# A change to a kernel

A Trainium2 kernel in raw Bass. Each change is traced through the code before it is run; then its result is given, and at the end why.

## The inputs

The reference program's inputs, by name, type and shape:

~~~text
x: float32 [8, 256, 512]
cond_2048: float32 [8, 512]
L0_cond_W_emb: float32 [512, 1024]
L0_cond_b_emb: float32 [1024]
L0_cond_g_norm: float32 [512]
L0_cond_W_qkv: float32 [512, 1536]
L0_cond_g_q: float32 [32]
L0_cond_g_k: float32 [32]
L0_cond_W_out: float32 [512, 512]
L0_ffn_norm_w: float32 [512]
L0_ffn_gate_w: float32 [32, 512]
L0_ffn_w13: float32 [32, 512, 512]
L0_ffn_w2: float32 [32, 256, 512]
L0_ffn_shared_gate_w: float32 [512, 256]
L0_ffn_shared_up_w: float32 [512, 256]
L0_ffn_shared_down_w: float32 [256, 512]
~~~

## The kernel

This version passes the check below. Parts that the changes do not touch are left out, as marked.

~~~python
from contextlib import ExitStack
import concourse.bass as bass
from concourse import mybir
F32 = mybir.dt.float32
F32R = mybir.dt.float32r
I32 = mybir.dt.int32
U32 = mybir.dt.uint32
ALU = mybir.AluOpType
ACT = mybir.ActivationFunctionType
AX_X = mybir.AxisListType.X
P = 128
NB, SEQ, D = 8, 256, 512
KC = D // P
HEADS, DH = 16, 32
TPB = SEQ // P
NT = NB * TPB
NTOK = NB * SEQ
HPC = P // DH
HPU = 2
UNITS = HEADS // HPU
BLK = HPU * TPB
E, I, TOPK = 32, 256, 4
# ... lines 23 to 29 stand in the diff
OBUF = 4
FIRST, LAST, MID1, MID2 = range(OBUF)
PIECE = D
PIECES = WN // PIECE
PIECES1 = W1N // PIECE
# ... lines 35 to 63 left out
def wait(eng, sem, value):
    if isinstance(value, int) and value <= 0:
        return
    eng.wait_ge(sem, value)
def adaln_moe_kernel(nc, x, cond, W_emb, b_emb, g_norm, W_qkv, g_q, g_k, W_out, norm_w, gate_w, w13, w2,
# ... lines 69 to 75 stand in the diff
    eo_t = eo_d.rearrange("(t p) d -> t p d", p=P)
    with ExitStack() as ctx:
        def sb(name, shape, dt=F32):
            return ctx.enter_context(nc.sbuf_tensor(name, shape, dt))
        def pb(name, shape):
            return ctx.enter_context(nc.psum_tensor(name, shape, F32))
        def sem(name):
            return ctx.enter_context(nc.semaphore(name))
        x_all = sb("x_all", [P, NT, D])
        wbuf = sb("wbuf", [P, WBUF, WN])
# ... lines 86 to 94 left out
        nw = sb("nw", [P, D])
        gate_rows = sb("gate_rows", [E, D])
        gateT = sb("gateT", [P, KC, E])
# ... lines 98 to 104 stand in the diff
        xsq = sb("xsq", [P, D])
        ssx = sb("ssx", [P, 2])
        rsx = sb("rsx", [P, 2])
        sq = sb("sq", [P, D])
# ... lines 109 to 112 left out
        kq_sb = sb("kq_sb", [P, 2, D])
# ... lines 114 to 128 left out
        idxf = sb("idxf", [P, TPB, TOPK])
        wexp = sb("wexp", [P, NT, TOPK])
        wsum = sb("wsum", [P, NT])
        wrec = sb("wrec", [P, NT])
        w_all = sb("w_all", [P, NT, TOPK])
        onehot = sb("onehot", [P, TPB, TOPK, E])
        mask = sb("mask", [P, TPB, E])
        cum = sb("cum", [P, TPB, E])
        posk = sb("posk", [P, TPB, TOPK])
# ... lines 138 to 147 stand in the diff
        idx_cur = sb("idx_cur", [P, CH], I32)
        scat_cur = sb("scat_cur", [P, TPB, TOPK], I32)
        tok_cur = sb("tok_cur", [P, TPB], I32)
        xT_hi = sb("xT_hi", [P, KC, P], F32R)
        xT_lo = sb("xT_lo", [P, KC, P], F32R)
        sg = sb("sg", [P, I])
        hid = sb("hid", [P, I])
        hidT_hi = sb("hidT_hi", [P, IC, P], F32R)
        hidT_lo = sb("hidT_lo", [P, IC, P], F32R)
        rows_c = wbuf[:, :, :].rearrange("p a n -> p (a n)")[:, 0:2 * 4 * D].rearrange("p (a k n) -> p a k n", a=2, k=4)
# ... lines 158 to 160 left out
        with ExitStack() as first_use:
            wqkv = early("wqkv", [P, KC, 3 * D])
            wout = early("wout", [P, KC, D])
            qk_hat = early("qk_hat", [P, 4, D])
            qT = early("qT", [P, TPB, KC, P])
            kT = early("kT", [P, KC, TPB, P])
            xs = early("xs", [P, 2, D])
            xmT = early("xmT", [P, 2, KC, P])
            v_next = early("v_next", [P, TPB, D])
            v_sb = early("v_sb", [P, TPB, D])
# ... lines 171 to 177 stand in the diff
        psF = pb("psF", [P, D])
        psG1 = psS[:, 0, 0, :, :].rearrange("p a n -> p (a n)")
        psXT = psS[:, 0, 1, :, :].rearrange("p a (c n) -> p (a c) n", n=P)
        psG2 = psS[:, 1, 0, :, :].rearrange("p a n -> p (a n)")
        psHT = psS[:, 1, 1, 0, :].rearrange("p (c n) -> p c n", n=P)
        x_loaded = sem("x_loaded")
        emb_loaded, wemb_loaded, wqkv_loaded, wout_loaded = (sem(f"{n}_loaded") for n in ("emb", "wemb", "wqkv", "wout"))
        small_loaded, gate_loaded = sem("small_loaded"), sem("gate_loaded")
        zeros_set, ident_raw, consts_ready, table_cleared = sem("zeros_set"), sem("ident_raw"), sem("consts_ready"), sem("table_cleared")
        embT_ps, embT_sb, ss_ps, ss_added, mod_step, mod_ready = (sem(n) for n in ("embT_ps", "embT_sb", "ss_ps", "ss_added", "mod_step", "mod_ready"))
        gateT_ps, gateT_sb, wout_ready, gqk_step, nw_ready = (sem(n) for n in ("gateT_ps", "gateT_sb", "wout_ready", "gqk_step", "nw_ready"))
        xsq_done, rsx_done, xs_ready, xT_ps, xT_sb = (sem(n) for n in ("xsq_done", "rsx_done", "xs_ready", "xT_ps", "xT_sb"))
        kq_ps, kq_sq, kq_ss, kq_rs, kq_hat, v_ps, v_ready = (sem(n) for n in ("kq_ps", "kq_sq", "kq_ss", "kq_rs", "kq_hat", "v_ps", "v_ready"))
        kq_copied, h_copied, v_moved, qk_ps, qk_ready = (sem(n) for n in ("kq_copied", "h_copied", "v_moved", "qk_ps", "qk_ready"))
        scores_ready, max_ready, exp_done, sums_read = (sem(n) for n in ("scores_ready", "max_ready", "exp_done", "sums_read"))
        pT_ps, pT_sb0, pT_sb1, pv_done, probs_ready = (sem(n) for n in ("pT_ps", "pT_sb0", "pT_sb1", "pv_done", "probs_ready"))
        oT_ready, h_ps, hsq_done, rsh_done, xn_ready, h_added = (sem(n) for n in ("oT_ready", "h_ps", "hsq_done", "rsh_done", "xn_ready", "h_added"))
        nT_ps, nT_ready, rt_ps, lg_ready, xn_stored = (sem(n) for n in ("nT_ps", "nT_ready", "rt_ps", "lg_ready", "xn_stored"))
        top_done, rt_step, wexp_in, wexp_done, mask_ready, pos_ps, totals_ps, w_ready = (sem(n) for n in ("top_done", "rt_step", "wexp_in", "wexp_done", "mask_ready", "pos_ps", "totals_ps", "w_ready"))
        scat_ready, meta_ready, scattered, tab_loaded, tabf_ready, tabT_ps, idx_ready = (sem(n) for n in ("scat_ready", "meta_ready", "scattered", "tab_loaded", "tabf_ready", "tabT_ps", "idx_ready"))
        rows_in = [sem(f"rows_in{c}") for c in range(CH)]
        idx_copied, w_loaded = sem("idx_copied"), sem("w_loaded")
        xt_done, xTs_ready, g1_done, sg_ready, hid_ready, ht_done, hidT_ready, g2_done, orow_ready = (
            sem(n) for n in ("xt_done", "xTs_ready", "g1_done", "sg_ready", "hid_ready", "ht_done", "hidT_ready", "g2_done", "orow_ready"))
# ... lines 202 to 208 stand in the diff
        x_eps, h_eps, kq_eps = sem("x_eps"), sem("h_eps"), sem("kq_eps")
        w_hi, w_split, xhi_done, hhi_done = (sem(n) for n in ("w_hi", "w_split", "xhi_done", "hhi_done"))
        ws_loaded, eo_complete, gqk_ready, cum_ready, cum_next, slots_ready, cnt_step, w_step = (
            sem(n) for n in ("ws_loaded", "eo_complete", "gqk_ready", "cum_ready", "cum_next", "slots_ready", "cnt_step", "w_step"))
        block = ctx.enter_context(nc.Block())
        def batches(eng, body):
            body(0, True, False, False)
            with eng.Fori(1, NB - 2) as b:
                body(b, False, False, False)
# ... lines 218 to 227 stand in the diff
            return wbuf[:, f % WBUF, cols], wsplit[:, f % 2, cols], wsplit[:, f % 2, lows]
        HI_PIECES = (range(0, 3), range(3, 4), range(4, PIECES))
        LO_PIECES = (range(0, 2), range(2, 4), range(4, PIECES))
        NO_PIECES = ((), (), ())
# ... lines 232 to 234 left out
        def _(sp):
            sp.dma_start(x_all[:, 0:TPB, :], x_t[0:TPB].rearrange("t p d -> p t d")).then_inc(x_loaded, 16)
# ... lines 237 to 240 left out
            for b in range(1, NB):
                sp.wait_ge(x_loaded, 16 * b)
                sp.dma_start(x_all[:, TPB * b:TPB * (b + 1), :],
                             x_t[TPB * b:TPB * (b + 1)].rearrange("t p d -> p t d")).then_inc(x_loaded, 16)
            def load_expert(e):
                dst = wbuf[:, (e + 1) % WBUF, :]
                sp.dma_start(dst[:, 0:W1N].rearrange("p (k n) -> p k n", k=KC),
                             w13[e].rearrange("(k p) n -> p k n", p=P)).then_inc(w_loaded, 16)
# ... lines 249 to 264 stand in the diff
            with sp.Fori(0, NB) as b:
                for t in range(TPB):
                    sp.wait_ge(xn_ready, TPB * b + t + 1)
                    sp.dma_start(xn_t[TPB * b + t], xn[:, t, :]).then_inc(xn_stored, 16)
                    sp.wait_ge(xn_stored, 16 * (TPB * b + t + 1))
                    sp.sem_inc(xn_free, 1)
            sp.wait_ge(w_split, PIECES)
            sp.wait_ge(w_loaded, 64)
            load_expert(2)
# ... lines 274 to 326 stand in the diff
            def pool_wait(sem, value):
                wait(pool, sem, value)
                if not isinstance(value, int):
                    pool.sem_inc(pool_passed, 1)
            pool.memset(zeros_i[:, :], 0).then_inc(zeros_set, 1)
# ... lines 332 to 338 stand in the diff
            pool_wait(ident_raw, 5)
            pool.affine_select(out=ident[:, :], in_=ident[:, :], compare_op=ALU.not_equal, fill=1.0, base=0,
                               pattern=[[-1, P]], channel_multiplier=1).then_inc(consts_ready, 1)
            pool.affine_select(out=tri[:, :], in_=ones[:, :], compare_op=ALU.is_ge, fill=0.0, base=-1,
                               pattern=[[1, P]], channel_multiplier=-1).then_inc(consts_ready, 1)
# ... lines 344 to 381 left out
            def shared_rows(j):
                for c in range(CH):
                    if not (isinstance(j, int) and j == 0):
                        pool_wait(xt_done, (j - 1) * CH + c + 1)
                    pool.dma_start(xrows[:, c, :], xn_t[j * CH + c]).then_inc(rows_in[c], 16)
# ... lines 387 to 395 left out
            def body(b, first, last, before_last):
# ... lines 397 to 399 left out
                for u in range(UNITS):
# ... lines 401 to 407 left out
                    if last and u == 0:
                        pool_wait(v_ready, NT)
                        pool_wait(xn_stored, 16 * CH)
                        shared_rows(0)
            batches(pool, body)
            for t in range(TPB):
                product_rs("op", NB - 1, t)
            scatter(NB - 1)
# ... lines 416 to 434 stand in the diff
                    pool.indirect_dma_start(
                        out=xrows[:, c, :], out_offset=None, in_=xn_d,
                        in_offset=bass.IndirectOffsetOnAxis(ap=idx_cur[:, c:c + 1], axis=0)).then_inc(rows_in[c], 16)
                rows(0)
                rows(1)
                with pool.If(more_steps > 1):
                    rows(2)
                    with pool.If(more_steps > 2):
# ... lines 443 to 447 left out
            pool_wait(idx_ready, 1)
            pool_wait(meta_ready, 1)
            gather(0)
# ... lines 451 to 456 stand in the diff
                pool.tensor_copy(slot_cur[:, a, :], slot_i[:, tile, :]).then_inc(slot_copied, 1)
                pool_wait(slot_copied, tile + 1)
                for k in range(TOPK):
                    pool.indirect_dma_start(
                        out=rows_c[:, a, k, :], out_offset=None, in_=eo_d,
                        in_offset=bass.IndirectOffsetOnAxis(ap=slot_cur[:, a, k:k + 1], axis=0)).then_inc(rows_c_in[a], 16)
# ... lines 463 to 468 left out
        def _(pe):
# ... lines 470 to 496 left out
            def small(task, b, u, in_loop=True):
# ... lines 498 to 513 left out
                if kind == "pos":
                    wait(pe, cum_ready, b + off + 1)
                    dst = psP[:, bank, 0, 0:TPB * E]
# ... lines 517 to 559 left out
            before = []
            for kind, _, t in BIG[2:]:
                big((kind, 0, t), 0, before)
                before = [copy_of(kind, 0, t)]
# ... lines 564 to 566 left out
            def body(b, first, last, before_last):
                def transposed_probs(u):
# ... lines 569 to 574 left out
                    for kind, bb, t in held:
# ... lines 576 to 578 left out
                        done = {"xT": xT_sb, "nT": nT_ready, "qk": qk_ready, "rt": lg_ready}[kind]
# ... lines 580 to 621 left out
            pe.wait_ge(lg_ready, NT)
            pe.matmul(psP[:, 0, 0, 0:E], ones[:, :], cum[:, TPB - 1, :], start=True, stop=False)
            pe.matmul(psP[:, 0, 0, 0:E], ones[:, :], mask[:, TPB - 1, :], start=False, stop=True).then_inc(totals_ps, 1)
            def split_parts(x_hi, x_lo, base, n):
                for c in range(n):
                    hi, lo = slice(base + c * D, base + (c + 1) * D), slice(WN + base + c * D, WN + base + (c + 1) * D)
# ... lines 628 to 630 left out
            def step_gate_up(k, w):
                wait(pe, xTs_ready, k + 1)
# ... lines 633 to 640 stand in the diff
                    return
                wait(pe, hidT_ready, k + 1)
                wait(pe, orow_ready, k)
                for hT, cols, start, stop in split_parts(hidT_hi, hidT_lo, W1N, IC):
                    mm = pe.matmul(psG2, hT, w[:, cols], start=start, stop=stop)
                mm.then_inc(g2_done, 1)
            def step_hidden(k):
                wait(pe, hid_ready, k + 1)
                transposes(psHT, hid[:, :], k=IC).then_inc(ht_done, 1)
            def rest(k, k_before, rows, w_before, w_wait=None):
                if rows is not None:
                    step_rows(*rows)
                if w_wait is not None:
                    pe.wait_ge(w_split, w_wait)
                step_down(k_before, w_before)
                step_hidden(k)
            def weights(e):
                return wsplit[:, (e + 1) % 2, :], PIECES * (e + 2)
            def first_product(k, e):
# ... lines 660 to 709 stand in the diff
                tile = TPB * b + t
                wait(act, x_loaded, 16 * (b + 1))
                wait(act, rsx_done, tile - 1)
                wait(act, xsq_done, tile)
                act.activation(xsq[:, :], x_all[:, tile, :], ACT.Square, accum_out=ssx[:, t:t + 1]).then_inc(xsq_done, 1)
# ... lines 715 to 796 left out
            def weights_hi(f, i):
                raw, hi, _ = piece_of(f, i)
# ... lines 799 to 804 left out
            def rows_hi(k):
                act.wait_ge(xt_done, k + 1)
                act.activation(xT_hi[:, :, :], psXT, ACT.Copy).then_inc(xhi_done, 1)
            def out_rows(k, buf, stored):
                act.wait_ge(g2_done, k + 1)
                wait(act, orow_stored[buf], 16 * stored)
                act.activation(orow[:, buf, :], psG2, ACT.Copy).then_inc(orow_ready, 1)
            def front(k, more=True, split=None, pieces=()):
                act.wait_ge(g1_done, k + 1)
                act.activation(sg[:, :], psG1[:, 0:I], ACT.Silu).then_inc(sg_ready, 1)
                if more:
                    rows_hi(k + 1)
# ... lines 817 to 878 stand in the diff
                tile = TPB * b + t
                wait(dve, rsx_done, tile + 1)
                wait(dve, xT_ps, tile - 1)
                dve.tensor_scalar(xs[:, t, :], x_all[:, tile, :], rsx[:, t:t + 1], None, ALU.mult).then_inc(xs_ready, 1)
            def product_sums(kind, b, t):
                tile = TPB * b + t
                if kind == "op":
                    wait(dve, h_copied, tile + 1)
                    dve.tensor_tensor(x_all[:, tile, :], h_sb[:, t, :], x_all[:, tile, :], ALU.add).then_inc(h_added, 1)
# ... lines 888 to 950 left out
            def choose(b):
# ... lines 952 to 962 left out
                dve.tensor_tensor(wexp[:, bass.ds(tile0, TPB), :], top8[:, :, 0:TOPK], top8[:, :, 0:1].to_broadcast([P, TPB, TOPK]),
                                  ALU.subtract).then_inc(wexp_in, 1)
                wait(dve, rt_step, steps + 1)
# ... lines 966 to 972 stand in the diff
                dve.reduce_sum(mask[:, :, :], onehot[:, :, :, :].rearrange("p t k e -> p t e k"), AX_X).then_inc(mask_ready, 1)
                wait(dve, mask_ready, b + 1)
                wait(dve, cum_next, b + 1)
                dve.tensor_tensor(cum[:, 1, :], cum[:, 0, :], mask[:, 0, :], ALU.add).then_inc(cum_ready, 1)
            def place(b, bank):
                steps = ROUTE_STEPS * b
                wait(dve, pos_ps, b + 1)
                dve.tensor_tensor(onehot[:, :, :, :], onehot[:, :, :, :],
                                  psP[:, bank, 0, 0:TPB * E].rearrange("p (t e) -> p t e", e=E).unsqueeze(2).to_broadcast([P, TPB, TOPK, E]),
                                  ALU.mult).then_inc(rt_step, 1)
                if not (isinstance(b, int) and b == NB - 1):
                    dve.tensor_tensor(cum[:, 0, :], cum[:, 1, :], mask[:, 1, :], ALU.add).then_inc(cum_next, 1)
# ... lines 985 to 987 left out
                dve.tensor_scalar(over[:, :, :], posk[:, :, :], float(CAP), float(SKIP), ALU.is_ge, ALU.mult).then_inc(rt_step, 1)
                dve.tensor_scalar(posk[:, :, :], posk[:, :, :], float(CAP - 1), None, ALU.min).then_inc(rt_step, 1)
                wait(dve, rt_step, steps + 7)
                dve.scalar_tensor_tensor(out=slot[:, :, :], in0=idxf[:, :, :], scalar=float(CAP), in1=posk[:, :, :],
                                         op0=ALU.mult, op1=ALU.add).then_inc(rt_step, 1)
                wait(dve, rt_step, steps + 8)
# ... lines 994 to 1000 stand in the diff
                    wait(dve, scores_ready, n + 1)
                    wait(dve, exp_done, n - 1)
# ... lines 1003 to 1064 left out
            def hidden(k):
                wait(dve, sg_ready, k + 1)
                dve.tensor_tensor(hid[:, :], psG1[:, I:2 * I], sg[:, :], ALU.mult).then_inc(hid_ready, 1)
            def rows_lo(k):
                dve.wait_ge(xhi_done, k + 1)
                dve.tensor_tensor(xT_lo[:, :, :], psXT, xT_hi[:, :, :], ALU.subtract).then_inc(xTs_ready, 1)
            def front(k, more=True, split=None, pieces=()):
                hidden(k)
                if more:
# ... lines 1074 to 1136 stand in the diff
            dve.wait_ge(w_step, 1)
            dve.reciprocal(wrec[:, :], wsum[:, :]).then_inc(w_step, 1)
# ... lines 1139 to 1169 stand in the diff
def kernel(**inputs):
    import numpy as np
    from concourse import bacc
# ... lines 1173 to 1179 left out
    out = nc.dram_tensor("out_rows", (NB, SEQ, D), F32, kind="ExternalOutput").ap()
# ... lines 1181 to 1183 left out
~~~

## The check

Each version is built for the chip and then run in the instruction-level simulator with its race detector on. The run must end, and the outputs must be finite and agree with the reference within bounds. A version can fail by a data race, a semaphore race, a deadlock, NaN or inf, wrong values, a read of memory that it has not written, or a refusal by the build. The simulator fills memory that was never written with NaN and refuses most reads of bytes that still belong to an earlier tile.

## Change 1, to the kernel above

~~~diff
--- before.py
+++ after.py
@@ -23,7 +23,8 @@
 IC = I // P
 CAP = 2 * NTOK * TOPK // E
 CH = CAP // P
-SH = NTOK // CAP
+SF = 2
+SR = NT - SF * CH
 W1N, W2N = KC * 2 * I, IC * D
 WN = W1N + W2N
 WBUF = 3
@@ -69,7 +70,7 @@
                      w_gate, w_up, w_down, out):
     xn_d = nc.dram_tensor("xn_scratch", [NTOK, D], F32).ap()
     tab_d = nc.dram_tensor("slot_table", [E * CAP, 1], I32).ap()
-    eo_d = nc.dram_tensor("expert_rows", [NTOK + E * CAP, D], F32).ap()
+    eo_d = nc.dram_tensor("expert_rows", [E * CAP, D], F32).ap()
     x_t = x.rearrange("b (t p) d -> (b t) p d", p=P)
     out_t = out.rearrange("b (t p) d -> (b t) p d", p=P)
     xn_t = xn_d.rearrange("(t p) d -> t p d", p=P)
@@ -98,7 +99,7 @@
         ident = sb("ident", [P, P])
         tri = sb("tri", [P, P])
         ones = sb("ones", [P, P])
-        iota_e = sb("iota_e", [P, E])
+        iota_e = sb("iota_e", [P, E + 1])
         tok_id = sb("tok_id", [P, NT], I32)
         zeros_f = sb("zeros_f", [P, 2, D])
         zeros_i = sb("zeros_i", [P, P], I32)
@@ -138,10 +139,10 @@
         over = sb("over", [P, TPB, TOPK])
         slot = sb("slot", [P, TPB, TOPK])
         slot_i = sb("slot_i", [P, NT, TOPK], I32)
-        cnt = sb("cnt", [1, 3, 2, E])
-        cnt_sum = sb("cnt_sum", [1, 2, E])
-        meta_f = sb("meta_f", [1, E, 4])
-        meta = sb("meta", [1, E, 4], I32)
+        cnt = sb("cnt", [1, 3, 2, E + 1])
+        cnt_sum = sb("cnt_sum", [1, E + 1])
+        meta_f = sb("meta_f", [1, E + 1, 4])
+        meta = sb("meta", [1, E + 1, 4], I32)
         tab_i = sb("tab_i", [P, P], I32)
         tab_f = sb("tab_f", [P, P])
         idx_all = sb("idx_all", [P, P], I32)
@@ -171,7 +172,6 @@
         wsplit = sb("wsplit", [P, 2, 2 * WN], F32R)
         xrows = sb("xrows", [P, CH, D])
         orow = sb("orow", [P, OBUF, D])
-        rows_s = xrows[:, 0:2, :]
         psS = pb("psS", [P, 2, HPU, TPB, SEQ])
         psP = pb("psP", [P, 2, KC, P])
         psO = pb("psO", [P, D])
@@ -202,7 +202,7 @@
         orow_stored = [sem(f"orow_stored{i}") for i in range(OBUF)]
         slot_copied, acc_step, acc_done = sem("slot_copied"), sem("acc_step"), sem("acc_done")
         rows_c_in = [sem(f"rows_c_in{a}") for a in range(2)]
-        rows_s_in = [sem(f"rows_s_in{a}") for a in range(2)]
+        rows_rear = [sem(f"rows_rear{c}") for c in range(CH)]
         out_stored = sem("out_stored")
         eo_zeroed, pool_passed, xn_free = sem("eo_zeroed"), sem("pool_passed"), sem("xn_free")
         dve_passed = sem("dve_passed")
@@ -218,10 +218,10 @@
             body(NB - 2, False, False, True)
             body(NB - 1, False, True, False)
         def steps_of(eng, e):
-            before = eng.value_load(meta[0:1, e, 0:1], min_val=SH * CH - 1, max_val=(SH + E) * CH)
-            return before, before + 1, eng.value_load(meta[0:1, e, 1:2], min_val=1, max_val=CH - 1)
-        def loads_of(eng, e, c):
-            return eng.value_load(meta[0:1, e, c:c + 1], min_val=SH - 1, max_val=SH + E)
+            before = eng.value_load(meta[0:1, e, 0:1], min_val=SF * CH - 1, max_val=(SF + E) * CH)
+            return before, before + 1, eng.value_load(meta[0:1, e, 1:2], min_val=0, max_val=CH - 1)
+        def extra_before(eng, e, c):
+            return eng.value_load(meta[0:1, e, c:c + 1], min_val=0, max_val=E)
         def piece_of(f, i):
             cols = slice(i * PIECE, (i + 1) * PIECE)
             lows = slice(WN + i * PIECE, WN + (i + 1) * PIECE)
@@ -249,16 +249,18 @@
                 sp.dma_start(dst[:, W1N:WN].rearrange("p (k n) -> p k n", k=IC),
                              w2[e].rearrange("(k p) n -> p k n", p=P)).then_inc(w_loaded, 16)
             sp.wait_ge(ss_ps, 1)
-            w1_shared = wbuf[:, 0, 0:W1N].rearrange("p (k n) -> p k n", k=KC)
-            sp.dma_start(w1_shared[:, :, 0:I], w_gate.rearrange("(k p) n -> p k n", p=P)).then_inc(ws_loaded, 16)
-            sp.dma_start(w1_shared[:, :, I:2 * I], w_up.rearrange("(k p) n -> p k n", p=P)).then_inc(ws_loaded, 16)
-            sp.dma_start(wbuf[:, 0, W1N:WN].rearrange("p (k n) -> p k n", k=IC),
-                         w_down.rearrange("(k p) n -> p k n", p=P)).then_inc(ws_loaded, 16)
+            def load_shared():
+                w1_shared = wbuf[:, 0, 0:W1N].rearrange("p (k n) -> p k n", k=KC)
+                sp.dma_start(w1_shared[:, :, 0:I], w_gate.rearrange("(k p) n -> p k n", p=P)).then_inc(ws_loaded, 16)
+                sp.dma_start(w1_shared[:, :, I:2 * I], w_up.rearrange("(k p) n -> p k n", p=P)).then_inc(ws_loaded, 16)
+                sp.dma_start(wbuf[:, 0, W1N:WN].rearrange("p (k n) -> p k n", k=IC),
+                             w_down.rearrange("(k p) n -> p k n", p=P)).then_inc(ws_loaded, 16)
+            load_shared()
             load_expert(0)
             sp.wait_ge(w_loaded, 32)
             load_expert(1)
             sp.wait_ge(zeros_set, 2)
-            eo_cap = eo_d[NTOK:NTOK + E * CAP, :].rearrange("(e c p) d -> e p c d", c=CH, p=P)
+            eo_cap = eo_d.rearrange("(e c p) d -> e p c d", c=CH, p=P)
             with sp.Fori(0, E) as e:
                 sp.dma_start(eo_cap[e, :, 2:CH, :], zeros_f[:, :, :]).then_inc(eo_zeroed, 16)
             sp.wait_ge(eo_zeroed, 16 * E)
@@ -274,53 +276,50 @@
             def store(step, row_tile, buf):
                 sp.wait_ge(orow_ready, step + 1)
                 sp.dma_start(eo_t[row_tile], orow[:, buf, :]).then_inc(orow_stored[buf], 16)
-            def shared(j):
-                for c, buf in enumerate((FIRST, MID1, MID2, LAST)):
-                    store(j * CH + c, j * CH + c, buf)
             def expert(e, fetch):
-                j = SH + e
                 before, s, more_steps = steps_of(sp, e)
                 if fetch:
                     sp.wait_ge(w_split, PIECES * (e + 2))
                     sp.wait_ge(w_loaded, 32 * (e + 3))
                     load_expert(e + WBUF)
-                store(s, j * CH, FIRST)
+                store(s, e * CH, FIRST)
                 with sp.If(more_steps > 1):
-                    store(s + 1, j * CH + 1, MID1)
+                    store(s + 1, e * CH + 1, MID1)
                     with sp.If(more_steps > 2):
-                        store(s + 2, j * CH + 2, MID2)
+                        store(s + 2, e * CH + 2, MID2)
                     with sp.Else():
                         pass
                 with sp.Else():
                     pass
-                store(s + more_steps, j * CH + more_steps, LAST)
-            shared(0)
-            with sp.Fori(1, SH) as j:
-                shared(j)
+                return s + more_steps, e * CH + more_steps
             sp.wait_ge(meta_ready, 1)
             with sp.Fori(0, E - WBUF) as e:
-                expert(e, True)
-            for e in range(E - WBUF, E):
-                expert(e, False)
+                store(*expert(e, True), LAST)
+            sp.wait_ge(w_split, PIECES * (E - WBUF + 2))
+            load_shared()
+            for e in range(E - WBUF, E - 1):
+                store(*expert(e, False), LAST)
+            before_last, _, _ = steps_of(sp, E - 1)
+            before_rear, _, _ = steps_of(sp, E)
+            stored_mids = [extra_before(sp, E, c) for c in (2, 3)]
+            def load_rows(i, turned):
+                sp.wait_ge(xt_done, turned)
+                sp.dma_start(xrows[:, i % CH, :], xn_t[SF * CH + i]).then_inc(rows_rear[i % CH], 16)
+            load_rows(0, before_last + 2)
+            last_of_all = expert(E - 1, False)
+            for i in range(1, CH):
+                load_rows(i, before_rear + 1)
+            store(*last_of_all, LAST)
             for buf in (FIRST, LAST):
-                sp.wait_ge(orow_stored[buf], 16 * (SH + E))
-            mids = [loads_of(sp, E - 1, c) + 1 for c in (2, 3)]
-            for buf, count in zip((MID1, MID2), mids):
+                sp.wait_ge(orow_stored[buf], 16 * E)
+            for buf, count in zip((MID1, MID2), stored_mids):
                 sp.wait_ge(orow_stored[buf], 16 * count)
                 sp.sem_inc(eo_complete, 1)
-            def load_shared(tile, a):
-                sp.dma_start(rows_s[:, a, :], eo_t[tile]).then_inc(rows_s_in[a], 16)
-            for a in range(2):
-                load_shared(a, a)
-            def finish(i, more):
-                for a in range(2):
-                    sp.wait_ge(acc_done, 2 * i + a + 1)
-                    sp.dma_start(out_t[2 * i + a], x_all[:, 2 * i + a, :]).then_inc(out_stored, 16)
-                    if more:
-                        load_shared(2 * i + 2 + a, a)
-            with sp.Fori(0, NT // 2 - 1) as i:
-                finish(i, True)
-            finish(NT // 2 - 1, False)
+            for i in range(CH, SR):
+                load_rows(i, before_rear + (2 + i - CH))
+            with sp.Fori(0, NT) as tile:
+                sp.wait_ge(acc_done, tile + 1)
+                sp.dma_start(out_t[tile], x_all[:, tile, :]).then_inc(out_stored, 16)
             sp.wait_ge(out_stored, 16 * NT)
         @block.gpsimd
         def _(pool):
@@ -332,7 +331,7 @@
             pool.memset(zeros_f[:, :, :], 0.0).then_inc(zeros_set, 1)
             pool.memset(ident[:, :], 0.0).then_inc(ident_raw, 1)
             pool.memset(ones[:, :], 1.0).then_inc(ident_raw, 1)
-            pool.iota(iota_e[:, :], [[1, E]], base=0, channel_multiplier=0,
+            pool.iota(iota_e[:, :], [[1, E + 1]], base=0, channel_multiplier=0,
                       allow_small_or_imprecise_dtypes=True).then_inc(ident_raw, 1)
             pool.iota(tok_id[:, :], [[P, NT]], base=0, channel_multiplier=1).then_inc(ident_raw, 1)
             pool.memset(minus_half[:, :], -0.5).then_inc(ident_raw, 1)
@@ -416,19 +415,17 @@
             shared_rows(1)
             pool_wait(scattered, 16 * NT * TOPK)
             pool.dma_start(tab_i[:, :], tab_d.rearrange("(p n) a -> p (n a)", p=P)).then_inc(tab_loaded, 16)
-            for j in range(2, SH):
-                shared_rows(j)
             def gather(e):
                 for c in range(CH):
-                    loads = SH + e if c < 2 or isinstance(e, int) else loads_of(pool, e - 1, c) + 1
+                    loads = e + SF if c < 2 else extra_before(pool, e, c) + SF
                     pool_wait(rows_in[c], 16 * loads)
                 pool.tensor_copy(idx_cur[:, :], idx_all[:, bass.ds(e * CH, CH)]).then_inc(idx_copied, 1)
                 pool_wait(idx_copied, e + 1)
                 if isinstance(e, int) and e == 0:
-                    prev = (SH - 1) * CH - 1
+                    prev = (SF - 1) * CH - 1
                 else:
-                    prev = pool.value_load(meta[0:1, e - 1, 0:1], min_val=SH * CH - 1, max_val=(SH + E) * CH)
-                before = pool.value_load(meta[0:1, e, 0:1], min_val=SH * CH - 1, max_val=(SH + E) * CH)
+                    prev = pool.value_load(meta[0:1, e - 1, 0:1], min_val=SF * CH - 1, max_val=(SF + E) * CH)
+                before = pool.value_load(meta[0:1, e, 0:1], min_val=SF * CH - 1, max_val=(SF + E) * CH)
                 more_steps = pool.value_load(meta[0:1, e, 1:2], min_val=1, max_val=CH - 1)
                 def rows(c):
                     pool_wait(xt_done, (prev + c + 2) if c < 2 else before + 1)
@@ -451,6 +448,7 @@
             with pool.Fori(1, E) as e:
                 gather(e)
             pool_wait(eo_complete, 2)
+            pool_wait(w_split, PIECES * (E + 2))
             def gather_slots(i, a, tile):
                 if i is not None:
                     pool_wait(acc_done, 2 * i + a + 1)
@@ -633,8 +631,8 @@
                 for xT, cols, start, stop in split_parts(xT_hi, xT_lo, 0, KC):
                     mm = pe.matmul(psG1, xT, w[:, cols], start=start, stop=stop)
                 mm.then_inc(g1_done, 1)
-            def step_rows(c, count):
-                wait(pe, rows_in[c], 16 * count)
+            def step_rows(c, count, loaded=rows_in):
+                wait(pe, loaded[c], 16 * count)
                 transposes(psXT, xrows[:, c, :]).then_inc(xt_done, 1)
             def step_down(k, w):
                 if isinstance(k, int) and k < 0:
@@ -660,50 +658,52 @@
                 w, split = weights(e)
                 pe.wait_ge(w_split, split - PIECES + PIECES1)
                 step_gate_up(k, w)
-            def shared(j_before, last):
+            def shared(k, nxt, w_before=None):
                 w = wsplit[:, 0, :]
-                j = j_before + 1
-                for c in range(CH):
-                    k = j_before * CH + (CH + c)
-                    step_gate_up(k, w)
-                    nxt = (c + 1, j + 1) if c < CH - 1 else (None if last else (0, j + 2))
-                    rest(k, j_before * CH + (CH + c - 1), nxt, w)
+                step_gate_up(k, w)
+                rest(k, k - 1, nxt, w)
             def expert(e, last):
                 before, s, more_steps = steps_of(pe, e)
                 w, split = weights(e)
                 w_before = wsplit[:, e % 2, :]
-                rest(s, before, (1, SH + e + 1), w_before)
+                rest(s, before, (1, e + (SF + 1)), w_before)
                 step_gate_up(s + 1, w)
                 with pe.If(more_steps > 1):
-                    rest(s + 1, s, (2, loads_of(pe, e, 2) + 1), w, split)
+                    rest(s + 1, s, (2, extra_before(pe, e, 2) + (SF + 1)), w, split)
                     step_gate_up(s + 2, w)
                     with pe.If(more_steps > 2):
-                        rest(s + 2, s + 1, (3, loads_of(pe, e, 3) + 1), w)
+                        rest(s + 2, s + 1, (3, extra_before(pe, e, 3) + (SF + 1)), w)
                         step_gate_up(s + 3, w)
                     with pe.Else():
                         pass
                 with pe.Else():
                     pass
                 k = s + more_steps
-                rest(k, before + more_steps, None if last else (0, SH + e + 2), w, split)
-                if last:
-                    step_down(k, w)
-                else:
-                    first_product(k + 1, e + 1)
+                rest(k, before + more_steps, (0, 1, rows_rear) if last else (0, e + (SF + 2)), w, split)
+                first_product(k + 1, e + 1)
+            def rear():
+                before, k, _ = steps_of(pe, E)
+                w, split = weights(E)
+                for i in range(SR):
+                    nxt = ((i + 1) % CH, (i + 1) // CH + 1, rows_rear) if i + 1 < SR else None
+                    rest(k + i, before + i, nxt, w if i else wsplit[:, E % 2, :], None if i == 0 else split)
+                    if i + 1 < SR:
+                        step_gate_up(k + i + 1, w)
+                step_down(k + (SR - 1), w)
             step_rows(0, 1)
             pe.wait_ge(w_split, PIECES)
-            shared(-1, False)
-            with pe.Fori(0, SH - 2) as j_before:
-                shared(j_before, False)
-            shared(SH - 2, True)
+            for k in range(SF * CH):
+                c, j = (k + 1) % CH, (k + 1) // CH
+                shared(k, (c, j + 1) if k + 1 < SF * CH else None)
             pe.wait_ge(tabf_ready, 1)
             pe.transpose(psP[:, 0, 0, :], tab_f[:, :], ident[:, :]).then_inc(tabT_ps, 1)
             pe.wait_ge(meta_ready, 1)
-            step_rows(0, SH + 1)
-            first_product(SH * CH, 0)
+            step_rows(0, SF + 1)
+            first_product(SF * CH, 0)
             with pe.Fori(0, E - 1) as e:
                 expert(e, False)
             expert(E - 1, True)
+            rear()
         @block.scalar
         def _(act):
             def input_square(b, t):
@@ -817,62 +817,68 @@
                 for i in pieces:
                     weights_hi(split, i)
             def back(k, k_before, buf, stored, split=None, pieces=()):
-                if buf is not None:
+                if buf is None:
+                    if not (isinstance(k, int) and k == 0):
+                        act.wait_ge(g2_done, k)
+                else:
                     out_rows(k_before, buf, stored)
                 act.wait_ge(ht_done, k + 1)
                 act.activation(hidT_hi[:, :, :], psHT, ACT.Copy).then_inc(hhi_done, 1)
                 for i in pieces:
                     weights_hi(split, i)
-            def expert(e, last):
+            def expert(e, first, last):
                 before, s, more_steps = steps_of(act, e)
-                pieces, f = (NO_PIECES, None) if last else (HI_PIECES, e + 2)
-                if not last:
+                f = e + 2
+                if last:
+                    act.wait_ge(ws_loaded, 96)
+                else:
                     act.wait_ge(w_loaded, 32 * f)
-                back(s, before, LAST, e + (SH - 1), f, pieces[0])
+                if first:
+                    back(s, before, None, 0, f, HI_PIECES[0])
+                else:
+                    back(s, before, LAST, e - 1, f, HI_PIECES[0])
                 with act.If(more_steps > 1):
-                    front(s + 1, True, f, pieces[1])
-                    back(s + 1, s, FIRST, SH + e, f, pieces[2])
-                    mid1 = loads_of(act, e, 2)
+                    front(s + 1, True, f, HI_PIECES[1])
+                    back(s + 1, s, FIRST, e, f, HI_PIECES[2])
+                    mid1 = extra_before(act, e, 2)
                     with act.If(more_steps > 2):
-                        mid2 = loads_of(act, e, 3)
+                        mid2 = extra_before(act, e, 3)
                         front(s + 2)
                         back(s + 2, s + 1, MID1, mid1)
-                        front(s + 3, not last)
+                        front(s + 3)
                         back(s + 3, s + 2, MID2, mid2)
                     with act.Else():
-                        front(s + 2, not last)
+                        front(s + 2)
                         back(s + 2, s + 1, MID1, mid1)
                 with act.Else():
-                    front(s + 1, not last, f, pieces[1])
-                    back(s + 1, s, FIRST, SH + e, f, pieces[2])
-                if last:
-                    out_rows(s + more_steps, LAST, SH + e)
-                else:
-                    front(s + more_steps + 1)
-            def shared(j_before, first_expert):
-                if first_expert:
-                    act.wait_ge(w_loaded, 32)
-                for c, buf in enumerate((LAST, FIRST, MID1, MID2)):
-                    k = j_before * CH + (CH + c)
-                    pieces = HI_PIECES if first_expert else NO_PIECES
-                    front(k, not (first_expert and c == CH - 1), 1, pieces[1] if c == 1 else ())
-                    if isinstance(k, int) and k == 0:
-                        buf = None
-                    back(k, j_before * CH + (CH + c - 1), buf, j_before + 1 if c else j_before, 1,
-                         pieces[2 * c] if c < 2 else ())
+                    front(s + 1, True, f, HI_PIECES[1])
+                    back(s + 1, s, FIRST, e, f, HI_PIECES[2])
+                front(s + more_steps + 1)
+            def shared(k, pieces_front=(), pieces_back=()):
+                front(k, k + 1 < SF * CH, 1, pieces_front)
+                back(k, k - 1, None, 0, 1, pieces_back)
+            def rear():
+                before, k, _ = steps_of(act, E)
+                for i in range(SR):
+                    back(k + i, before + i, None if i else LAST, E - 1)
+                    if i + 1 < SR:
+                        front(k + i + 1, i + 2 < SR)
             rows_hi(0)
-            shared(-1, False)
+            for k in range((SF - 1) * CH):
+                shared(k)
             act.wait_ge(wexp_in, NB)
             act.activation(wexp[:, :, :], wexp[:, :, :], ACT.Exp).then_inc(wexp_done, 1)
-            with act.Fori(0, SH - 2) as j_before:
-                shared(j_before, False)
-            shared(SH - 2, True)
-            rows_hi(SH * CH)
+            act.wait_ge(w_loaded, 32)
+            for c in range(CH):
+                shared((SF - 1) * CH + c, HI_PIECES[1] if c == 1 else (), HI_PIECES[2 * c] if c < 2 else ())
+            rows_hi(SF * CH)
             act.wait_ge(meta_ready, 1)
-            front(SH * CH)
-            with act.Fori(0, E - 1) as e:
-                expert(e, False)
-            expert(E - 1, True)
+            front(SF * CH)
+            expert(0, True, False)
+            with act.Fori(1, E - 1) as e:
+                expert(e, False, False)
+            expert(E - 1, False, True)
+            rear()
         @block.vector
         def _(dve):
             def input_scale(b, t):
@@ -966,7 +972,7 @@
                 dve.tensor_copy(idxf[:, :, :], idx8[:, :, 0:TOPK]).then_inc(rt_step, 1)
                 wait(dve, rt_step, steps + 2)
                 dve.tensor_tensor(onehot[:, :, :, :].rearrange("p t k e -> p (t k) e"),
-                                  iota_e[:, :].unsqueeze(1).to_broadcast([P, TPB * TOPK, E]),
+                                  iota_e[:, 0:E].unsqueeze(1).to_broadcast([P, TPB * TOPK, E]),
                                   idxf[:, :, :].rearrange("p t k -> p (t k)").unsqueeze(2).to_broadcast([P, TPB * TOPK, E]),
                                   ALU.is_equal).then_inc(rt_step, 1)
                 wait(dve, rt_step, steps + 3)
@@ -994,7 +1000,7 @@
                 wait(dve, scattered, 16 * TPB * TOPK * b)
                 dve.tensor_tensor(scat_cur[:, :, :], slot[:, :, :], over[:, :, :], ALU.add).then_inc(scat_ready, 1)
                 dve.tensor_copy(tok_cur[:, :], tok_id[:, bass.ds(TPB * b, TPB)]).then_inc(scat_ready, 1)
-                dve.tensor_scalar(slot_i[:, bass.ds(TPB * b, TPB), :], slot[:, :, :], float(NTOK), None, ALU.add).then_inc(slots_ready, 1)
+                dve.tensor_copy(slot_i[:, bass.ds(TPB * b, TPB), :], slot[:, :, :]).then_inc(slots_ready, 1)
             def body(b, first, last, before_last):
                 def row_max(u):
                     n = UNITS * b + u
@@ -1074,63 +1080,85 @@
                     rows_lo(k + 1)
                 for i in pieces:
                     weights_lo(split, i)
-            def back(k, split=None, pieces=()):
+            def add_shared(k, tile):
+                dve.wait_ge(g2_done, k + 1)
+                dve.wait_ge(h_added, tile + 1)
+                dve.tensor_tensor(x_all[:, tile, :], psG2, x_all[:, tile, :], ALU.add).then_inc(orow_ready, 1)
+            def back(k, split=None, pieces=(), add=None):
+                if add is not None:
+                    add_shared(*add)
                 dve.wait_ge(hhi_done, k + 1)
                 dve.tensor_tensor(hidT_lo[:, :, :], psHT, hidT_hi[:, :, :], ALU.subtract).then_inc(hidT_ready, 1)
                 for i in pieces:
                     weights_lo(split, i)
-            rows_lo(0)
-            def expert(e, last):
+            def shared(k, pieces_front=(), pieces_back=()):
+                front(k, k + 1 < SF * CH, 1, pieces_front)
+                back(k, 1, pieces_back, (k - 1, k - 1) if k else None)
+            def expert(e, first):
                 before, s, more_steps = steps_of(dve, e)
-                pieces, f = (NO_PIECES, None) if last else (LO_PIECES, e + 2)
-                back(s, f, pieces[0])
+                f = e + 2
+                back(s, f, LO_PIECES[0], (SF * CH - 1, SF * CH - 1) if first else None)
                 with dve.If(more_steps > 1):
-                    front(s + 1, True, f, pieces[1])
-                    back(s + 1, f, pieces[2])
+                    front(s + 1, True, f, LO_PIECES[1])
+                    back(s + 1, f, LO_PIECES[2])
                     with dve.If(more_steps > 2):
                         front(s + 2)
                         back(s + 2)
                     with dve.Else():
                         pass
-                    front(s + more_steps, not last)
+                    front(s + more_steps)
                     back(s + more_steps)
                 with dve.Else():
-                    front(s + 1, not last, f, pieces[1])
-                    back(s + 1, f, pieces[2])
-                if not last:
-                    front(s + more_steps + 1)
-            def shared(j, first_expert):
-                for c in range(CH):
-                    pieces = LO_PIECES if first_expert else NO_PIECES
-                    front(j * CH + c, not (first_expert and c == CH - 1), 1, pieces[1] if c == 1 else ())
-                    back(j * CH + c, 1, pieces[2 * c] if c < 2 else ())
-            shared(0, False)
+                    front(s + 1, True, f, LO_PIECES[1])
+                    back(s + 1, f, LO_PIECES[2])
+                front(s + more_steps + 1)
+            def combine(tile, a, loads):
+                dve.wait_ge(rows_c_in[a], 16 * TOPK * loads)
+                for k in range(TOPK):
+                    if k:
+                        wait(dve, acc_step, (TOPK - 1) * tile + k)
+                    add = dve.scalar_tensor_tensor(out=x_all[:, tile, :], in0=rows_c[:, a, k, :], scalar=w_all[:, tile, k:k + 1],
+                                                   in1=x_all[:, tile, :], op0=ALU.mult, op1=ALU.add)
+                    add.then_inc(acc_step if k < TOPK - 1 else acc_done, 1)
+            def rear():
+                before, k, _ = steps_of(dve, E)
+                for i in range(SR):
+                    back(k + i, add=(before + i, SF * CH + i - 1) if i else None)
+                    if i + 1 < SR:
+                        front(k + i + 1, i + 2 < SR)
+                    combine(i, i % 2, i // 2 + 1)
+                add_shared(before + SR, NT - 1)
+                dve.wait_ge(orow_ready, k + SR)
+            rows_lo(0)
+            for k in range((SF - 1) * CH):
+                shared(k)
             dve.wait_ge(totals_ps, 1)
             total = psP[0:1, 0, 0, 0:E]
-            dve.tensor_scalar(cnt[:, 0, 0, :], total, float(2 * P), None, ALU.is_gt).then_inc(cnt_step, 1)
-            dve.tensor_scalar(cnt[:, 0, 1, :], total, float(3 * P), None, ALU.is_gt).then_inc(cnt_step, 1)
-            dve.wait_ge(cnt_step, 2)
-            dve.tensor_tensor(cnt_sum[:, 0, :], cnt[:, 0, 0, :], cnt[:, 0, 1, :], ALU.add).then_inc(cnt_step, 1)
-            src, dst, spare, done = cnt[:, 0, :, :], cnt[:, 1, :, :], cnt[:, 2, :, :], 3
+            dve.memset(cnt[:, 0, :, 0:1], 0.0).then_inc(cnt_step, 1)
+            dve.memset(meta_f[:, E, 1:2], 0.0).then_inc(cnt_step, 1)
+            dve.tensor_scalar(cnt[:, 0, 0, 1:E + 1], total, float(2 * P), None, ALU.is_gt).then_inc(cnt_step, 1)
+            dve.tensor_scalar(cnt[:, 0, 1, 1:E + 1], total, float(3 * P), None, ALU.is_gt).then_inc(cnt_step, 1)
+            dve.wait_ge(cnt_step, 4)
+            dve.scalar_tensor_tensor(out=meta_f[:, 0:E, 1], in0=cnt[:, 0, 0, 1:E + 1], scalar=1.0, in1=cnt[:, 0, 1, 1:E + 1],
+                                     op0=ALU.add, op1=ALU.add).then_inc(cnt_step, 1)
+            src, dst, spare, done = cnt[:, 0, :, :], cnt[:, 1, :, :], cnt[:, 2, :, :], 5
             sh = 1
-            while sh < E:
+            while sh < E + 1:
                 dve.wait_ge(cnt_step, done)
                 dve.tensor_copy(dst[:, :, 0:sh], src[:, :, 0:sh]).then_inc(cnt_step, 1)
-                dve.tensor_tensor(dst[:, :, sh:E], src[:, :, sh:E], src[:, :, 0:E - sh], ALU.add).then_inc(cnt_step, 1)
+                dve.tensor_tensor(dst[:, :, sh:E + 1], src[:, :, sh:E + 1], src[:, :, 0:E + 1 - sh], ALU.add).then_inc(cnt_step, 1)
                 done += 2
                 src, dst, spare = dst, spare, src
                 sh *= 2
             dve.wait_ge(cnt_step, done)
-            dve.tensor_scalar(meta_f[:, :, 1], cnt_sum[:, 0, :], 1.0, None, ALU.add).then_inc(cnt_step, 1)
-            dve.tensor_scalar(meta_f[:, :, 2:4].rearrange("p e k -> p k e"), src, float(SH - 1), None, ALU.add).then_inc(cnt_step, 1)
-            dve.tensor_tensor(cnt_sum[:, 1, :], src[:, 0, :], src[:, 1, :], ALU.add).then_inc(cnt_step, 1)
+            dve.tensor_copy(meta_f[:, :, 2:4].rearrange("p e k -> p k e"), src).then_inc(cnt_step, 1)
+            dve.tensor_tensor(cnt_sum[:, :], src[:, 0, :], src[:, 1, :], ALU.add).then_inc(cnt_step, 1)
+            dve.wait_ge(cnt_step, done + 2)
+            dve.scalar_tensor_tensor(out=cnt_sum[:, :], in0=iota_e[0:1, :], scalar=2.0, in1=cnt_sum[:, :],
+                                     op0=ALU.mult, op1=ALU.add).then_inc(cnt_step, 1)
             dve.wait_ge(cnt_step, done + 3)
-            dve.scalar_tensor_tensor(out=cnt_sum[:, 1, :], in0=iota_e[0:1, :], scalar=2.0, in1=cnt_sum[:, 1, :],
-                                     op0=ALU.mult, op1=ALU.add).then_inc(cnt_step, 1)
+            dve.tensor_scalar(meta_f[:, :, 0], cnt_sum[:, :], float(SF * CH - 1), None, ALU.add).then_inc(cnt_step, 1)
             dve.wait_ge(cnt_step, done + 4)
-            dve.scalar_tensor_tensor(out=meta_f[:, :, 0], in0=cnt_sum[:, 1, :], scalar=float(SH * CH - 1), in1=cnt_sum[:, 0, :],
-                                     op0=ALU.add, op1=ALU.subtract).then_inc(cnt_step, 1)
-            dve.wait_ge(cnt_step, done + 5)
             dve.tensor_copy(meta[:, :, :], meta_f[:, :, :]).then_inc(meta_ready, 1)
             dve.wait_ge(wexp_done, 1)
             dve.reduce_sum(wsum[:, :], wexp[:, :, :], AX_X).then_inc(w_step, 1)
@@ -1139,31 +1167,24 @@
             dve.wait_ge(w_step, 2)
             dve.tensor_tensor(w_all[:, :, :], wexp[:, :, :], wrec[:, :].unsqueeze(2).to_broadcast([P, NT, TOPK]),
                               ALU.mult).then_inc(w_ready, 1)
-            with dve.Fori(1, SH - 1) as j:
-                shared(j, False)
-            shared(SH - 1, True)
+            for c in range(CH):
+                shared((SF - 1) * CH + c, LO_PIECES[1] if c == 1 else (), LO_PIECES[2 * c] if c < 2 else ())
             dve.wait_ge(tab_loaded, 16)
             dve.tensor_copy(tab_f[:, :], tab_i[:, :]).then_inc(tabf_ready, 1)
             dve.wait_ge(tabT_ps, 1)
             dve.tensor_copy(idx_all[:, :], psP[:, 0, 0, :]).then_inc(idx_ready, 1)
-            rows_lo(SH * CH)
+            rows_lo(SF * CH)
             dve.wait_ge(meta_ready, 1)
-            front(SH * CH)
-            with dve.Fori(0, E - 1) as e:
+            front(SF * CH)
+            expert(0, True)
+            with dve.Fori(1, E) as e:
                 expert(e, False)
-            expert(E - 1, True)
             dve.wait_ge(w_ready, 1)
-            with dve.Fori(0, NT // 2) as i:
+            dve.wait_ge(orow_ready, SF * CH)
+            rear()
+            with dve.Fori(SR // 2, NT // 2) as i:
                 for a in range(2):
-                    tile = 2 * i + a
-                    dve.wait_ge(rows_s_in[a], 16 * (i + 1))
-                    dve.tensor_tensor(x_all[:, tile, :], x_all[:, tile, :], rows_s[:, a, :], ALU.add).then_inc(acc_step, 1)
-                    dve.wait_ge(rows_c_in[a], 16 * TOPK * (i + 1))
-                    for k in range(TOPK):
-                        dve.wait_ge(acc_step, TOPK * tile + k + 1)
-                        add = dve.scalar_tensor_tensor(out=x_all[:, tile, :], in0=rows_c[:, a, k, :], scalar=w_all[:, tile, k:k + 1],
-                                                       in1=x_all[:, tile, :], op0=ALU.mult, op1=ALU.add)
-                        add.then_inc(acc_step if k < TOPK - 1 else acc_done, 1)
+                    combine(2 * i + a, a, i + 1)
 _INS = ["x", "cond_2048", "L0_cond_W_emb", "L0_cond_b_emb", "L0_cond_g_norm", "L0_cond_W_qkv", "L0_cond_g_q", "L0_cond_g_k",
         "L0_cond_W_out", "L0_ffn_norm_w", "L0_ffn_gate_w", "L0_ffn_w13", "L0_ffn_w2", "L0_ffn_shared_gate_w",
         "L0_ffn_shared_up_w", "L0_ffn_shared_down_w"]
~~~

### Trace

1. The diff in order.
   - Constants: SH goes; SF = 2, SR = 8.
   - DRAM and slots: `eo_d` loses its NTOK prefix; `slot_i` loses `+NTOK`.
   - Tables: `iota_e`, `cnt`, `meta_f`, `meta` grow to E+1; `cnt_sum` shrinks.
   - Semaphores: `rows_s_in` is replaced by `rows_rear`; `rows_s` goes.
   - SP: shared weights load twice, shared stores go, rear rows load, and output is one loop.
   - Pool: two shared row groups, new counts in `gather`, a new `w_split` wait.
   - PE, ACT, DVE: eight shared steps first, `rear()` last. DVE adds psG2 into `x_all` through `add_shared`, which increments `orow_ready`. The tables and `combine` are rewritten.

2. Constants: NT=16, CAP=512, CH=4, WN=3072, PIECES=6, PIECES1=4. `eo_d` has 16384 rows, 128 tiles. The last store tile is 31*4+3=127, in bounds. SP zeroes chunks 2 and 3, and chunks 0 and 1 are always stored, since more_steps is at least 1. Slots e*512+pos match tiles e*4+c.

3. Are the tables complete and counted right? Two memsets and two `tensor_scalar` ops give cnt_step 4, and the `meta_f[:, 0:E, 1]` write makes 5. Shifts 1, 2, 4, 8, 16, 32 each add 2, so done=17. Index 0 is zero, so the scan over 33 entries is an exclusive prefix at e and the total at E. Copy and sum reach 19 (`done + 2`), the iota step 20, column 0 21 (`done + 4`). Column 1 at E is the memset. All 33x4 entries are written before the copy to `meta`. Column 0 is 7+2e+extras: 7 for e=0, at most 135 for E, within max_val 136. The 33-wide operands match in shape.

4. Shared rows. Pool fills each `rows_in[c]` twice. PE starts with (0,1); k=0 asks (1,1), k=3 asks (0,2), k=7 nothing. Then `step_rows(0, SF + 1)` asks 48, the first gather. `gather(0)` has prev=3, so `rows(0)` waits `xt_done` 5, just after step 4 turned xrows[0]; `rows(1)` waits 6; chunks 2 and 3 wait before+1=8. For e, chunk c<2 waits prev+c+2, the previous expert's own transpose. Counts for chunks 2 and 3 are prefix plus SF, the loads actually made.

5. Can DVE and ACT both incrementing `orow_ready` confuse a wait? `add_shared` gives increments 1 to 8. ACT's first, for step 8, waits `g2_done` 9, and PE's `step_down(8)` first does `wait(pe, orow_ready, k)` with 8. At the tail, DVE's add of step before+1 waits `g2_done` before+2, which PE reaches only after orow_ready before+1, ACT's last. The engines' increments are therefore ordered.

6. ACT no longer copies psG2 in shared steps. Does `hidT_hi` get overwritten while PE reads it? With buf None, `act.wait_ge(g2_done, k)` precedes the copy. For expert 0, s=8 waits for 8, which also protects wsplit slot 0, last read by shared product 7, before f=2 is split into it. psG2 and psHT lie in separate 2 KiB banks, so DVE on psG2 and ACT on psHT do not collide.

7. Output buffers. FIRST at expert e waits 16e; LAST of expert e-1 is written at the start of e and waits 16(e-1). MID waits use prefix counts. In `rear`, `LAST if i==0` waits 16*31, the stores of experts 0 to 30. SP ends with 16*32 and the column totals, then raises eo_complete to 2.

8. Second shared weight load. f=33 uses wbuf slot 0, last held by f=30. SP waits 6*31=186, all pieces through f=30. ACT waits `ws_loaded` 96 before splitting f=33 into wsplit slot 1; PE's rear reads `wsplit[:, 33 % 2]`. Its first product waits 202, and `rest` with i=1 waits 204 before `step_down(k, w)`. At i=0 the old expert weights are slot E%2=0, correct for expert 31 (f=32).

9. `rows_c` lies over wbuf slot 0 and 1024 words of slot 1. Could Pool's gathers hit raw shared weights? `pool_wait(w_split, PIECES * (E + 2))` is 204, so every piece of f=33 has been read; slot 1 held f=31, done earlier.

10. Rear rows. `load_rows(0, before_last + 2)` follows expert 31's chunk 0 transpose. Rows 1 to 3 wait before_rear+1, all expert transposes. Row 4 waits before_rear+2, row 7 before_rear+5, each one past the transpose of its previous tenant. PE asks counts 1 for rows 0 to 3 and 2 for rows 4 to 7, matching. Each row is tile 8+i.

11. Is there a cycle at the tail? PE's last expert `rest` needs rear row 0, issued by SP after expert 30's stores. SP's rows 1 to 3 need only that expert's transposes. The final LAST store needs PE `step_down(before)`, which follows row 1. DVE `combine(0)` needs Pool, which needs eo_complete, which needs that store and ACT's i=0 `out_rows`; none needs `combine(0)`. SP then loads rows 4 to 7, which DVE's combines reach with gathers freed by `acc_done`. No other engine needs the output loop to start. No cycle.

12. Same-engine hazards on `x_all`: the Trainium skill's VectorE page says DRAIN does not make a read-after-write safe. Tiles 0 to 7 are covered by `dve.wait_ge(orow_ready, SF * CH)` before `rear()`. Tiles 8 to 15 are covered by `dve.wait_ge(orow_ready, k + SR)`, the exact number of steps. In `combine`, k=1 waits 3*tile+1, k=3 waits 3*tile+3; the fourth increments `acc_done`. Rear adds use steps before+i for tile 7+i, ending with before+8 for tile 15. Each add also waits `h_added`.

13. Gather slots: tile i of `rear` waits 64*(i//2+1) on parity i%2; the final loop runs i=4 to 7 with i+1. SP's output of tile t waits acc_done t+1. Both agree. The wait inside `weights_lo`, and Pool's wait before `shared_rows(1)`, are left out; f=1 and f=33 follow the same call pattern as other f.

14. Forecast: no printed line leads to a fault. The riskiest new access is the `rows_c` gather over the reloaded shared weights while the rear steps run, closed by the 204 wait on `w_split`. Next is the mixed `orow_ready`, closed by PE's wait before each down product. The version is expected to pass; the remaining risk is in left-out lines.

Verdict before the run: it passes the check (chance of passing: 83 in 100).

### Result

The version passed the check.

## Why change 1 passed

A near version deadlocked:

~~~text
DeadlockException: Deadlock detected!
simulate(): machine quiescent with 16 timeline(s) still parked — deadlock:
  Core 0: PE waits for SP, SP waits for ACT, ACT waits for PE.
  The program has branches, so an instruction said to be still to come may never run.
  Core 0: PE is stuck at I-3403 (Matmult, kernel.py:469): rows_rear0 (Sem198) is 0 and must be >= 16. SP I-431 (DMACopy, kernel.py:308) would add 16, but comes 15 instructions after I-390, where SP is stuck; 1 more instruction would add to it.
  Core 0: SP is stuck at I-390 (DMACopy, kernel.py:279): orow_ready (Sem188) is 91 and must be >= 92. ACT I-4962 (Activation, kernel.py:810) would add 1, but comes 2 instructions after 
~~~

From that version to this one:

~~~diff
--- before.py
+++ after.py
@@ -173,5 +173,4 @@
         xrows = sb("xrows", [P, CH, D])
         orow = sb("orow", [P, OBUF, D])
-        rows_s = xrows[:, 0:2, :]
         psS = pb("psS", [P, 2, HPU, TPB, SEQ])
         psP = pb("psP", [P, 2, KC, P])
@@ -301,12 +300,14 @@
             for e in range(E - WBUF, E - 1):
                 store(*expert(e, False), LAST)
+            before_last, _, _ = steps_of(sp, E - 1)
+            before_rear, _, _ = steps_of(sp, E)
+            stored_mids = [extra_before(sp, E, c) for c in (2, 3)]
+            def load_rows(i, turned):
+                sp.wait_ge(xt_done, turned)
+                sp.dma_start(xrows[:, i % CH, :], xn_t[SF * CH + i]).then_inc(rows_rear[i % CH], 16)
+            load_rows(0, before_last + 2)
             last_of_all = expert(E - 1, False)
-            before_rear = sp.value_load(meta[0:1, E, 0:1], min_val=SF * CH - 1, max_val=(SF + E) * CH)
-            stored_mids = [extra_before(sp, E, c) for c in (2, 3)]
-            def load_rows(i):
-                sp.wait_ge(xt_done, before_rear + 1 + max(0, i - CH + 1))
-                sp.dma_start(xrows[:, i % CH, :], xn_t[SF * CH + i]).then_inc(rows_rear[i % CH], 16)
-            for i in range(CH):
-                load_rows(i)
+            for i in range(1, CH):
+                load_rows(i, before_rear + 1)
             store(*last_of_all, LAST)
             for buf in (FIRST, LAST):
@@ -316,5 +317,5 @@
                 sp.sem_inc(eo_complete, 1)
             for i in range(CH, SR):
-                load_rows(i)
+                load_rows(i, before_rear + (2 + i - CH))
             with sp.Fori(0, NT) as tile:
                 sp.wait_ge(acc_done, tile + 1)
~~~

The easiest place to break is the handover to the tail. In the last expert, PE calls `rest(k, before + more_steps, (0, 1, rows_rear) if last else ...)`. `rest` runs `step_rows` first, so `step_down(k - 1)` stands behind rear row 0. The store of step k-1 needs that down product: `sp.wait_ge(orow_ready, step + 1)`. SP must therefore issue row 0 before it.

This version does: `load_rows(0, before_last + 2)` precedes `last_of_all = expert(E - 1, False)`. Its wait can be met, because expert 31's chunk 0 is turned at the end of expert 30. The later order also works. Rows 1 to 3 precede `store(*last_of_all, LAST)`, whose down product stands behind row 1.

The near version put row 0 after `expert(E - 1, False)`. The message shows the ring: PE at `rows_rear0` 0 of 16, SP at `orow_ready` 91 of 92, and SP's own DMA that would fill row 0 coming 15 instructions later. ACT waits for PE. The wait for 92 is the store of step 91, likely k-1 of the last expert; the message does not say which buffer. The rule comes from the code and the message: a queue's later instruction cannot release the wait it is stuck on.

On a chip. No chip run of this version is shown, and a pass in the simulator leaves that open.

The trace in hindsight. Step 11 decided it: it asked for a cycle at the tail and placed rear row 0 "after expert 30's stores", ahead of the last expert's. One clause there is false: "SP's rows 1 to 3 need only that expert's transposes". They also stand behind the FIRST and any MID stores in `expert(E - 1, False)`, which need `orow_ready` up to k, so `step_down(k - 1)` and hence row 0. The ring stays open only because row 0 is issued earlier, a dependence the step left out. Step 13 left open the wait inside `weights_lo` and the one before `shared_rows(1)`; the pass settles them for the simulator run. The mixed `orow_ready` of step 5 also ran without a race report.

To carry over. When a consumer's next load is moved to a queue that also stores results, check that the load precedes every store whose product the consumer computes only after that load, counting all stores inside the helper called in between.
